# A change to a kernel

A Trainium2 kernel in raw Bass. Each change is traced through the code before it is run; then its result is given, and at the end why.

## The inputs

From the reference program:

~~~python
kernel_name = 'mk_gnn_preln_d1_gnn_r8_3e21d9'
~~~

The reference program's inputs, by name, type and shape:

~~~text
x: float32 [12500, 256]
src: int32 [212500]
dst: int32 [212500]
edge_attr_64: float32 [212500, 64]
edge_weight: float32 [212500]
L0_gnn_w1: float32 [64, 256]
L0_gnn_b1: float32 [256]
L0_gnn_w2: float32 [256, 256]
L0_gnn_b2: float32 [256]
L0_gnn_ln_w: float32 [256]
L0_gnn_ln_b: float32 [256]
L0_gnn_wq: float32 [256, 256]
L0_gnn_bq: float32 [256]
L0_gnn_wk: float32 [256, 256]
L0_gnn_bk: float32 [256]
L0_gnn_wv: float32 [256, 256]
L0_gnn_bv: float32 [256]
L0_gnn_wo: float32 [256, 256]
L0_gnn_bo: float32 [256]
L0_gnn_gate: float32 [1]
~~~

## The kernel

This version passes the check below. Parts that the changes do not touch are left out, as marked.

~~~python
from contextlib import ExitStack
import concourse.bass as bass
from concourse import mybir
F32 = mybir.dt.float32
BF16 = mybir.dt.bfloat16
I16 = mybir.dt.int16
I32 = mybir.dt.int32
ALU = mybir.AluOpType
ACT = mybir.ActivationFunctionType
AX_X = mybir.AxisListType.X
P = 128
N = 12500
E = 212500
H = 256
NH, HD = 8, 32
NRBF = 64
EPS = 1e-5
BUCKETS = -(-N // P)
NPAD = BUCKETS * P
# ... lines 20 to 23 left out
GC = 8
GROUPS = -(-(COLS + 1) // GC)
CPAD = GROUPS * GC
# ... lines 27 to 35 left out
QB = 4
# ... lines 37 to 40 left out
NB = 9
# ... lines 42 to 44 left out
UNIT = 2 * P
USHIFT = 8
DEPTH = 8
UNITS = -(-((E + BUCKETS * (UNIT - 1)) // UNIT) // DEPTH) * DEPTH
SLOTS = UNITS * UNIT
FULL = E // UNIT
REC = H + 4
R_CUT, R_DST, R_LOC = H, H + 1, H + 2
TAB = 3 * H
ZROWS = 16
# ... lines 55 to 64 stand in the diff
    queries = nc.dram_tensor("query_table", [NPAD, H], F32).ap()
    base = nc.dram_tensor("x_plus_h", [NPAD, H], F32).ap()
    with ExitStack() as ctx:
        def sb(name, shape, dt, stack=ctx):
            return stack.enter_context(nc.sbuf_tensor(name, shape, dt))
        def sem(name):
            return ctx.enter_context(nc.semaphore(name))
# ... lines 72 to 86 stand in the diff
        def ps(name, shape, dt=F32):
            return st.enter_context(nc.psum_tensor(name, shape, dt))
        bucket = sb("bucket", [P, CPAD], BF16)
        meta = sb("meta", [P, CPAD, 4])
        pos = sb("pos", [P, CPAD])
        eq = sb("eq", [P, 7, TMAX], BF16)
        ids = sb("ids", [P, IDS])
        tri_f = sb("tri_f", [P, P])
# ... lines 95 to 101 left out
        last_piece = sb("last_piece", [BUCKETS, ZPIECES], I32)
        both = sb("both", [P, VBUCKETS // 2])
        both_i = sb("both_i", [P, VBUCKETS // 2], I32)
        odd_i = sb("odd_i", [P, VBUCKETS // 2], I32)
# ... lines 106 to 108 left out
        units_i = sb("units_i", [P, BUCKETS], I32)
# ... lines 110 to 128 left out
        rows = sb("rows", [P, RING, GC, REC])
        slot_i = sb("slot_i", [P, RING, GC], I32)
# ... lines 131 to 139 left out
        kvx = sb("kvx", [P, NB, TAB])
        qf = sb("qf", [P, NB, H])
        xnT = sb("xnT", [P, 2, P])
        early = kvx[:].rearrange("p t f -> p (t f)")
# ... lines 144 to 146 left out
        dst_i = qf[:].rearrange("p t f -> p (t f)")[:, 0:CPAD].bitcast(I32)
# ... lines 148 to 154 left out
        pair = rows[:, 1].rearrange("p c f -> p (c f)")[:, 0:CPAD // 2].bitcast(BF16)
# ... lines 156 to 191 left out
        def _(sp):
# ... lines 193 to 210 left out
            def load(g, q, turned):
                if turned is not None:
                    sp.wait_ge(s["rbf_turned"], turned)
                of = rbf_v[:, g * GC:(g + 1) * GC, :] if isinstance(g, int) else rbf_v[:, bass.ds(g * GC, GC), :]
# ... lines 215 to 228 left out
        def _(pool):
# ... lines 230 to 275 left out
            def body(i, lo):
                for k in range(BODY):
                    if lo < BATCHES and k in (2, 10):
                        power(i, lo, (2, 10).index(k))
                    scatter(i * BODY + k, k)
# ... lines 281 to 285 left out
        def _(dve):
            steps = [0]
            def link(ins):
                steps[0] += 1
                ins.then_inc(s["v"], 1)
                dve.wait_ge(s["v"], steps[0])
# ... lines 292 to 330 left out
            dve.tensor_tensor_scan(end_f[:], units_f[:], zero98[:], 0.0, ALU.add, ALU.add).then_inc(s["unit_ready"], 1)
# ... lines 332 to 336 left out
            link(dve.tensor_scalar(last_unit[:], end_col[:], float(ZPIECES), -float(ZPIECES), ALU.mult, ALU.add))
            link(dve.tensor_scalar(last_unit[:], last_unit[:], 0.0, None, ALU.max))
            dve.tensor_scalar(last_piece[:], piece[0:BUCKETS, :], last_unit[:, 0:1], None, ALU.add).then_inc(s["ends_ready"], 1)
            dve.tensor_scalar(unit_no, unit_no, end_col[:, 0:1], None, ALU.is_ge).then_inc(s["unit_ready"], 1)
            def compare(b, m, chunk, nth):
                lo, hi = CHUNKS[chunk]
                if m == 0 and not (isinstance(nth, int) and nth == 0):
                    dve.wait_ge(s["settled"], nth)
                c0, T = lo * BODY * GC, (hi - lo) * BODY * GC
                dve.tensor_scalar(eq[:, m, 0:T], bucket[:, c0:c0 + T], ids[:, bass.ds(b, 1)], None, ALU.is_equal).then_inc(s["compared"], 1)
            def count_up(b, m, chunk, nth):
# ... lines 348 to 350 left out
                if not (isinstance(nth, int) and nth == 0):
                    dve.wait_ge(s["settled"], nth)
                dve.tensor_tensor_scan(cs_ps[:, 0:T], eq[:, m, 0:T], eq[:, m, 0:T], run[:, bass.ds(b, 1)], ALU.add, ALU.max).then_inc(s["scanned"], 1)
            def settle(b, m, chunk, nth):
# ... lines 355 to 357 left out
                dve.sem_inc(s["scan_waited"], 1)
                dve.copy_predicated(pos[:, c0:c0 + T], eq[:, m, 0:T].bitcast(I16), cs_ps[:, 0:T])
                dve.tensor_copy(run[:, bass.ds(b, 1)], cs_ps[:, T - 1:T]).then_inc(s["settled"], 1)
            def row_equal(n):
# ... lines 362 to 364 left out
                dve.tensor_tensor(eqT[:, n % 2], bucketT[:, n * RB:(n + 1) * RB].unsqueeze(2).to_broadcast([P, RB, BUCKETS]),
                                  ids[:, 0:BUCKETS].unsqueeze(1).to_broadcast([P, RB, BUCKETS]), ALU.is_equal).then_inc(s["row_eq"], 1)
            def row_pick(n):
                if n > 1:
                    dve.wait_ge(s["row_summed"], n - 1)
                for c in range(RB // QB):
                    dve.wait_ge(s["row_ranked"], n * (RB // QB) + c + 1)
                    of = rank_ps[c][:, 0:QB * BUCKETS].rearrange("p (r b) -> p r b", r=QB)
                    dve.tensor_tensor(prod[:, n % 2, c * QB:(c + 1) * QB], eqT[:, n % 2, c * QB:(c + 1) * QB], of, ALU.mult).then_inc(s["row_prod"], 1)
            def row_sum(n):
                dve.wait_ge(s["row_prod"], (n + 1) * (RB // QB))
                dve.tensor_reduce(posT[:, n * RB:(n + 1) * RB], prod[:, n % 2], AX_X, ALU.add).then_inc(s["row_summed"], 1)
# ... lines 377 to 382 left out
            link(dve.tensor_scalar(src_i, src_i, P - 1, None, ALU.bitwise_and))
            dve.tensor_scalar(meta[:, :, 2], src_i, 1.0, 1.0, ALU.mult, ALU.add).then_inc(s["meta_ready"], 1)
            dve.wait_ge(s["edges_loaded"], 16 * 4)
            dve.tensor_scalar(meta[:, :, 1], dst_i, 1.0, 1.0, ALU.mult, ALU.add).then_inc(s["meta_ready"], 1)
            for n in range(BLOCKS):
                row_pick(n)
                if n + 2 < BLOCKS:
                    row_equal(n + 2)
                row_sum(n)
            dve.wait_ge(s["row_counted"], BLOCKS)
# ... lines 393 to 406 stand in the diff
                for t in range(a, b):
                    dve.bn_stats(stats[:, t, :], of[:, t, :]).then_inc(s["stats_done"], 1)
                if b < n:
                    return
                before = i * (2 * NB) + h * n
                dve.wait_ge(s["stats_done"], before + n)
                dve.sem_inc(s["stats_waited"], 1)
                for t in range(n):
                    dve.bn_aggr(mv[:, h, t, :], stats[:, t, :]).then_inc(s["aggregated"], 1)
                dve.wait_ge(s["aggregated"], before + n)
                dve.tensor_scalar(ve[:, h, 0:n], mv[:, h, 0:n, 1], EPS, None, ALU.add).then_inc(s["ve_done"], 1)
            def normaliser(i, lo, h):
# ... lines 419 to 421 left out
                dve.tensor_tensor(r2[:, h, 0:n], r0[:, h, 0:n], r0[:, h, 0:n], ALU.mult).then_inc(s["small"], 1)
                dve.wait_ge(s["small"], c + 1)
                dve.tensor_tensor(r2[:, h, 0:n], r2[:, h, 0:n], ve[:, h, 0:n], ALU.mult).then_inc(s["small"], 1)
                dve.wait_ge(s["small"], c + 2)
                dve.tensor_scalar(r2[:, h, 0:n], r2[:, h, 0:n], -0.5, 1.5, ALU.mult, ALU.add).then_inc(s["small"], 1)
                dve.wait_ge(s["small"], c + 3)
                dve.tensor_tensor(rs[:, h, 0:n], r0[:, h, 0:n], r2[:, h, 0:n], ALU.mult).then_inc(s["small"], 1)
                dve.wait_ge(s["small"], c + 4)
                dve.scalar_tensor_tensor(nb[:, h, 0:n], mv[:, h, 0:n, 0], -1.0, rs[:, h, 0:n], ALU.mult, ALU.mult).then_inc(s["small"], 1)
            def prepare(i, lo, k):
# ... lines 432 to 444 left out
                if k == 10:
                    dve.tensor_tensor(xg[:, 0:n], xg[:, 0:n], hg[:, 0:n], ALU.add).then_inc(s["base_half"], 1)
                if k == 11:
                    dve.wait_ge(s["base_half"], i + 1)
                    dve.tensor_tensor(xg[:, 0:n], xg[:, 0:n], bo_b[:].unsqueeze(1).to_broadcast([P, n, H]), ALU.add).then_inc(s["base_done"], 1)
                if k == 14:
                    normaliser(i, lo, 1)
            def finish_xn(i, lo, k):
                n = tiles_of(lo - 1)
                if k == 0:
                    dve.wait_ge(s["z_done"], i * NB if lo < BATCHES else BUCKETS)
                    dve.tensor_tensor(hg[:, 0:n], hg[:, 0:n], lnw_b[:].unsqueeze(1).to_broadcast([P, n, H]), ALU.mult).then_inc(s["lnw_done"], 1)
                if k == 2:
# ... lines 458 to 460 left out
                    dve.tensor_tensor(kvx[:, 0:n, 2 * H:3 * H], hg[:, 0:n], lnb_b[:].unsqueeze(1).to_broadcast([P, n, H]), ALU.add).then_inc(s["xn_done"], 1)
# ... lines 462 to 469 left out
            def body(i, lo):
# ... lines 471 to 502 left out
        def _(pe):
# ... lines 504 to 511 left out
            HU = UNITS // 2
# ... lines 513 to 536 left out
            def turn(g, k, i, final):
                pe.wait_ge(rbf_loaded[k % RING], 16 * (GROUPS // RING + 1) if final else (i * (BODY // RING) + k // RING) * 16 + 16)
                if not (isinstance(g, int) and g == 0):
                    pe.wait_ge(s["rT_out"], g)
                for c in range(4):
                    m = pe.transpose(rT_ps[:, c * P:(c + 1) * P], rbf_in[:, k % RING, c * P:(c + 1) * P], ident[:])
                m.then_inc(s["rbf_turned"], 1)
            def hidden(g, k, c):
# ... lines 545 to 548 left out
                for h in range(2):
                    half = slice(h * NRBF, (h + 1) * NRBF)
# ... lines 551 to 590 left out
            def body(i, lo):
                end = lo == BODIES - 1
                for k in range(BODY):
                    g = i * BODY + k
                    t = TILE_SLOTS.index(k) if 1 <= lo <= BATCHES and k in TILE_SLOTS[:tiles_of(lo - 1)] else None
                    more, more2 = not (end and k + 1 >= BODY), not (end and k + 2 >= BODY)
                    if more:
                        hidden(g + 1, k + 1, 0)
                    filters(g, k, 0)
                    filters(g, k, 1)
                    if more:
                        hidden(g + 1, k + 1, 1)
                    if more2:
                        turn(g + 2, k + 2, i, end and k + 2 == BODY - 1)
                    if t is not None:
                        node_turn(i, lo, t)
                    filters(g, k, 2)
                    filters(g, k, 3)
                    if t is not None:
                        node_tables(i, lo, t)
            bodies(pe, body)
        @block.scalar
        def _(act):
# ... lines 614 to 640 left out
            def evacuate(g, k):
                act.wait_ge(s["rbf_turned"], g + 1)
                if not (isinstance(g, int) and g < 2):
                    act.wait_ge(s["hid_done"], g * 2 - 2)
                act.activation(rT[:, k % 2, :], rT_ps[:], ACT.Copy).then_inc(s["rT_out"], 1)
# ... lines 646 to 658 left out
            def prepare(i, lo, k):
# ... lines 660 to 664 left out
                if k in (6, 7):
                    for t in range(0, 5) if k == 6 else range(5, n):
                        act.activation(hg[:, t, :], xg[:, t, :], ACT.Relu, bias=nb[:, 0, t:t + 1], scale=rs[:, 0, t:t + 1]).then_inc(s["h_done"], 1)
                if k == 12:
                    act.wait_ge(s["base_done"], i + 1)
                    to = base[bass.ds(i * (NB * P), n * P), :].rearrange("(t p) f -> p t f", p=P)
                    act.dma_start(to, xg[:, 0:n, :]).then_inc(s["base_stored"], 16)
# ... lines 672 to 676 left out
                if k in (14, 15):
                    for t in range(0, 5) if k == 14 else range(5, n):
                        act.activation(hg[:, t, :], hg[:, t, :], ACT.Identity, bias=nb[:, 1, t:t + 1], scale=rs[:, 1, t:t + 1]).then_inc(s["z_done"], 1)
            def store(i, lo):
                n = tiles_of(lo - 1)
                c = i * NB if lo < BATCHES else BUCKETS
                to = bass.ds((i - 1) * (NB * P), n * P)
                act.wait_ge(s["kv_out"], c)
                act.dma_start(table[to, :].rearrange("(t p) f -> p t f", p=P), kvx[:, 0:n, :]).then_inc(s["table_stored"], 16)
                act.wait_ge(s["q_out"], c)
                act.dma_start(queries[to, :].rearrange("(t p) f -> p t f", p=P), qf[:, 0:n, :]).then_inc(s["q_stored"], 16)
            evacuate(0, 0)
            silu(0, 0, 0)
            silu(0, 0, 1)
            evacuate(1, 1)
            settled = (0, BUCKETS, 2 * BUCKETS, 2 * BUCKETS + 100, 2 * BUCKETS + 200)
            def body(i, lo):
                end = lo == BODIES - 1
                for c, (begun, _) in enumerate(CHUNKS):
                    if lo == begun and c == 0:
                        act.wait_ge(s["first_placed"], 1)
                    elif lo == begun:
                        act.wait_ge(s["settled"], settled[c])
                for k in range(BODY):
                    g = i * BODY + k
                    t = TILE_SLOTS.index(k) if 1 <= lo <= BATCHES and k in TILE_SLOTS[:tiles_of(lo - 1)] else None
                    more, more2 = not (end and k + 1 >= BODY), not (end and k + 2 >= BODY)
                    if more:
                        silu(g + 1, k + 1, 0)
                    place(g, k, i, lo)
                    if more:
                        silu(g + 1, k + 1, 1)
                    if more2:
                        evacuate(g + 2, k + 2)
                    if t is not None:
                        act.wait_ge(s["xnt_ps"], (i - 1) * NB + t + 1)
                        act.activation(xnT[:].rearrange("p k e -> p (k e)"), tq_ps[:, 0:H], ACT.Copy).then_inc(s["xnt_sb"], 1)
                    if lo < BATCHES:
                        prepare(i, lo, k)
                    if k == BODY - 1 and 1 <= lo <= BATCHES:
                        store(i, lo)
            bodies(act, body)
# ... lines 719 to 985 stand in the diff
        def sb(name, shape, dt=F32):
            return st.enter_context(nc.sbuf_tensor(name, shape, dt))
        def ps(name, shape, dt=F32):
            return st.enter_context(nc.psum_tensor(name, shape, dt))
        ag = sb("fag", [P, 2, NG, H])
        agT = sb("fagT", [P, 2, 2, P])
        bs = sb("fbase", [P, 2, NG, H])
        ot = sb("fout", [P, 2, NG, H])
        t_ps = [ps(f"ft_ps{k}", [P, 4, P]) for k in range(2)]
        o_ps = [ps(f"fo_ps{k}", [P, 512]) for k in range(2)]
        s = {n: sem("f_" + n) for n in ("copied", "turned", "turned_out", "projected", "summed")}
        base_in = [sem(f"f_base_in{k}") for k in range(2)]
        stored = [sem(f"f_stored{k}") for k in range(2)]
        base_v = base.rearrange("(g t p) f -> g p t f", t=NG, p=P)
        out_v = out[0:(NGROUPS - 1) * NG * P, :].rearrange("(g t p) f -> g p t f", t=NG, p=P)
        PAIRS = NGROUPS // 2
        block = st.enter_context(nc.Block())
        def pairs(eng, body):
            for q in range(2):
                body(q, q, 0, True, False)
            with eng.Fori(1, PAIRS - 1) as i:
                for q in range(2):
                    body(i * 2 + q, q, i, False, False)
            for q in range(2):
                body(NGROUPS - 2 + q, q, PAIRS - 1, False, True)
        @block.sync
        def _(sp):
            def store(g, q):
                sp.wait_ge(s["summed"], g * NG + NG)
                to = out_v[g] if isinstance(g, int) else out_v[bass.ds(g, 1)].rearrange("a p t f -> p (a t) f")
                sp.dma_start(to, ot[:, q]).then_inc(stored[q], 16)
            def group(g, q, i, first, last):
                if not first:
                    store(g - 2, q)
                of = base_v[g] if isinstance(g, int) else base_v[bass.ds(g, 1)].rearrange("a p t f -> p (a t) f")
                sp.dma_start(bs[:, q], of).then_inc(base_in[q], 16)
            pairs(sp, group)
            store(NGROUPS - 2, 0)
            sp.wait_ge(s["summed"], BUCKETS)
            whole = (BUCKETS - 1) * P
            sp.dma_start(out[(NGROUPS - 1) * NG * P:whole, :].rearrange("(t p) f -> p t f", p=P), ot[:, 1, 0:NG - 1, :]).then_inc(stored[1], 16)
            sp.dma_start(out[whole:N, :], ot[0:LAST_ROWS, 1, NG - 1, :]).then_inc(stored[1], 16)
            sp.wait_ge(stored[0], 16 * PAIRS)
            sp.wait_ge(stored[1], 16 * (PAIRS + 1))
        @block.scalar
        def _(act):
            def group(g, q, i, first, last):
                for t in range(NG):
                    b = (q * NG + t) % 2
                    act.wait_ge(s["turned"], g * NG + t + 1)
                    if not (first and q * NG + t < 2):
                        act.wait_ge(s["projected"], g * NG + t - 1)
                    act.activation(agT[:, b], t_ps[b][:, 0:2, :], ACT.Copy).then_inc(s["turned_out"], 1)
            pairs(act, group)
        @block.tensor
        def _(pe):
# ... lines 1042 to 1067 left out
        def _(dve):
            def copy(g, q, first):
                if not first:
                    dve.wait_ge(s["turned"], g * NG - NG)
                of = aggr[:, g * NG:(g + 1) * NG, :] if isinstance(g, int) else aggr[:, bass.ds(g * NG, NG), :]
# ... lines 1073 to 1104 left out
~~~

## The check

Each version is built for the chip and then run in the instruction-level simulator with its race detector on. The run must end, and the outputs must be finite and agree with the reference within bounds. A version can fail by a data race, a semaphore race, a deadlock, NaN or inf, wrong values, a read of memory that it has not written, or a refusal by the build. The simulator fills memory that was never written with NaN and refuses most reads of bytes that still belong to an earlier tile. The race detector takes semaphore waits and drains, with what follows from them, as order. Queue order serves between TensorE's matmuls and transposes, except in the row-tile case below; on another engine it does not order a compute instruction's write after an earlier compute instruction's read, whatever the distance. It also counts as data races, when nothing orders them, two engines on one PSUM bank and 32-partition quadrant, reads included; two matmuls from different row tiles of one tiling mode into one bank and quadrant; and two Pool instructions in which different Q7 cores both read or both write the same 16 partitions, the cores being counted from each operand's start partition. A wait on an engine's compute instruction covers its earlier compute instructions. Most reads of SBUF or PSUM bytes last written under another tensor's name are refused, padding included.

## Change 1, to the kernel above

~~~diff
--- before.py
+++ after.py
@@ -55,10 +55,13 @@
 ZPIECES = UNIT // ZROWS
 KVDEPTH = 4
 MDEPTH = 4
-LAG = 3
-QLAG = 2
+RP = DEPTH // 2
+QLAG = 1
 NG = 7
 NGROUPS = BUCKETS // NG
+QC = 7
+QCHUNKS = BUCKETS // QC
+QAHEAD = 4
 def build(nc, x, src, dst, rbf, weight, w1, b1, w2, b2, ln_w, ln_b, wq, bq, wk, bk, wv, bv, wo, bo, gate, out):
     recs = nc.dram_tensor("records", [SLOTS, REC], F32).ap()
     table = nc.dram_tensor("kvx_table", [NPAD, TAB], F32).ap()
@@ -72,15 +75,14 @@
         ident = sb("ident", [P, P], F32)
         iota1 = sb("iota1", [P, P], F32)
         wos = sb("wos", [P, 2, H], F32)
-        unit_bucket = sb("unit_bucket", [1, UNITS + DEPTH], I32)
-        lagged_bucket = sb("lagged_bucket", [1, UNITS + 2 * DEPTH], I32)
+        unit_table = sb("unit_table", [1, 2 * (UNITS + 4 + DEPTH)], I32)
         prep(nc, sem, x, src, dst, rbf, weight, w1, b1, w2, b2, ln_w, ln_b, wq, bq, wk, bk, wv, bv, wo, bo,
-             gate, recs, table, queries, base, ident, iota1, wos, unit_bucket, lagged_bucket)
+             gate, recs, table, queries, base, ident, iota1, wos, unit_table)
         aggr = sb("aggr", [P, BUCKETS + QLAG, H], F32)
-        edges(nc, sem, recs, table, queries, ident, iota1, unit_bucket, lagged_bucket, aggr)
+        edges(nc, sem, recs, table, queries, ident, iota1, unit_table, aggr)
         finish(nc, sem, base, out, ident, wos, aggr)
 def prep(nc, sem, x, src, dst, rbf, weight, w1, b1, w2, b2, ln_w, ln_b, wq, bq, wk, bk, wv, bv, wo, bo,
-         gate, recs, table, queries, base, ident, iota1, wos, unit_bucket, lagged_bucket):
+         gate, recs, table, queries, base, ident, iota1, wos, unit_table):
     with ExitStack() as st:
         def sb(name, shape, dt=F32):
             return st.enter_context(nc.sbuf_tensor(name, shape, dt))
@@ -393,14 +395,15 @@
             link(dve.tensor_tensor(run[:, 0:BUCKETS], run[:, 0:BUCKETS], cs_ps[:, 2 * P:2 * P + BUCKETS], ALU.add))
             dve.wait_ge(s["row_turned"], 1)
             dve.tensor_copy(pos[:, 0:P], w_ps[1][:, 0, 0:P]).then_inc(s["first_placed"], 1)
+            of_unit = unit_table[:].rearrange("o (u a) -> o u a", a=2)
             HU = UNITS // 2
             dve.wait_ge(s["units_found"], 1)
             for k, of in enumerate((kv_ps, tq_ps)):
-                dve.tensor_scalar(unit_bucket[:, k * HU:(k + 1) * HU], of[0:1, 0:HU], float(BUCKETS - 1), None, ALU.min)
-                dve.tensor_scalar(lagged_bucket[:, LAG + k * HU:LAG + (k + 1) * HU], of[0:1, 0:HU], float(BUCKETS - 1), None, ALU.min)
-            dve.memset(lagged_bucket[:, 0:LAG], 0)
-            dve.memset(unit_bucket[:, UNITS:], 0)
-            dve.memset(lagged_bucket[:, LAG + UNITS:], 0).then_inc(s["unit_ready"], 1)
+                dve.tensor_scalar(of_unit[:, 4 + k * HU:4 + (k + 1) * HU, 0], of[0:1, 0:HU], float(BUCKETS - 1), None, ALU.min)
+            dve.memset(of_unit[:, 0:4, 0], 0)
+            link(dve.memset(of_unit[:, 4 + UNITS:, 0], 0))
+            dve.tensor_scalar(of_unit[:, 4:, 1], of_unit[:, 4:, 0], 1, None, ALU.bitwise_and)
+            dve.memset(of_unit[:, 0:4, 1], 1).then_inc(s["unit_ready"], 1)
             dve.wait_ge(s["params_loaded"], NPAR)
             def statistics(of, i, lo, h, a, b):
                 n = tiles_of(lo)
@@ -719,267 +722,298 @@
             act.wait_ge(s["base_stored"], 16 * BATCHES)
             act.wait_ge(s["table_stored"], 16 * BATCHES)
             act.wait_ge(s["q_stored"], 16 * BATCHES)
-def edges(nc, sem, recs, table, queries, ident, iota1, unit_bucket, lagged_bucket, aggr):
+def edges(nc, sem, recs, table, queries, ident, iota1, unit_table, aggr):
     with ExitStack() as st:
         def sb(name, shape, dt=F32):
             return st.enter_context(nc.sbuf_tensor(name, shape, dt))
         def ps(name, shape, dt=F32):
             return st.enter_context(nc.psum_tensor(name, shape, dt))
-        rec = sb("urec", [P, DEPTH, 2, REC])
-        dst_i = sb("udst", [P, DEPTH, 2], I32)
-        zrow = sb("uzero", [P, H])
-        kvx = sb("ukvx", [P, DEPTH, 2, TAB])
+        rec = sb("urec", [P, RP, 4, REC])
+        dst_i = sb("udst", [P, RP, 4], I32)
+        kvx = sb("ukvx", [P, RP, 4, TAB])
         iota_bf = sb("uiota_bf", [P, P], BF16)
-        ohb = sb("uonehot_bf", [P, DEPTH, 2, P], BF16)
         ident_bf = sb("uident_bf", [P, P], BF16)
-        oh = sb("uonehot", [P, DEPTH, 2, P])
-        ohc = sb("uonehot_cut", [P, DEPTH, 2, P])
-        ohT = sb("uonehotT", [P, 2, 2, P])
-        sc = sb("uscores", [P, 2, 2, NH])
-        mx = sb("umax", [P, 2, 2])
-        ex = sb("uexp", [P, 2, 2, NH])
-        sm = sb("usum", [P, 2, 2])
-        rc = sb("urecip", [P, 2, 2])
-        turn_ps = [ps(f"turn_ps{k}", [P, 4, P], BF16) for k in range(2)]
-        q_ps = [ps(f"uq_ps{k}", [P, 2, H]) for k in range(2)]
-        attn_ps = [ps(f"attn_ps{k}", [P, 512]) for k in range(2)]
-        ag_ps = [ps(f"ag_ps{k}", [P, 512]) for k in range(2)]
+        zeros_bf = sb("uzeros_bf", [P, H], BF16)
+        ohb = sb("uonehot_bf", [P, RP, 4, P], BF16)
+        ohc = sb("uonehot_cut", [P, RP, 4, P])
+        oh = sb("uonehot_share", [P, 2, 4, P])
+        ohT = sb("uonehotT", [P, 2, 4, P])
+        sc = sb("uscores", [P, 2, 4, NH])
+        mx = sb("umax", [P, 2, 4])
+        ex = sb("uexp", [P, 2, 4, NH])
+        sm = sb("usum", [P, 2, 4])
+        rc = sb("urecip", [P, 2, 4])
+        turn_ps = [ps(f"turn_ps{k}", [P, 8, P], BF16) for k in range(2)]
+        q_ps = [ps(f"uq_ps{k}", [P, 4, H]) for k in range(2)]
+        ag_ps = ps("ag_ps", [P, 2, 512])
         s = {n: sem("u_" + n) for n in (
-            "zeroed", "narrow", "blank", "dst_ready", "dst_waited", "onehot_ready", "cut_ready", "turned", "ohT_ready", "qe_done",
-            "qk_done", "phys_done", "scored", "weighted", "max_done", "exp_ready", "recip_done", "attn_ready",
-            "av_done", "ag_done", "ag_added")}
-        rec_in = [sem(f"u_rec_in{k}") for k in range(DEPTH)]
-        q_in = [sem(f"u_q_in{k}") for k in range(2)]
-        kvx_in = [sem(f"u_kvx_in{k}") for k in range(DEPTH)]
-        TURNS = UNITS // DEPTH
-        GATHER_AHEAD, SELECT_AHEAD, TURN_AHEAD = 5, 4, 2
-        rec_v = recs.rearrange("(u p j) f -> u p j f", p=P, j=2)
+            "zeroed", "narrow", "blank", "dst_ready", "dst_waited", "onehot_ready", "cut_ready", "share_ready", "turned", "ohT_ready", "qe_done",
+            "qk_done", "phys_done", "scored", "weighted", "max_done", "exp_ready", "recip_done",
+            "av_done", "ag_waited", "ag_done", "ag_added", "q_waited")}
+        rec_in = [sem(f"u_rec_in{k}") for k in range(RP)]
+        q_in = sem("u_q_in")
+        kvx_in = [sem(f"u_kvx_in{k}") for k in range(RP)]
+        PAIRS = UNITS // 2
+        TURNS = PAIRS // RP
+        GATHER_AHEAD, SELECT_AHEAD, TURN_AHEAD, QUERY_AHEAD, SUM_BEHIND, KEEP_BEHIND = 3, 3, 2, 1, 1, 2
+        ASKING = QCHUNKS - QAHEAD
+        rec_v = recs.rearrange("(v a p j) f -> v p a (j f)", a=2, p=P, j=2)
         q_v = queries.rearrange("(b p) f -> p b f", p=P)
-        def turns(eng, body):
-            for k in range(DEPTH):
+        def turns(eng, body, asking=None):
+            for k in range(RP):
                 body(k, k, 0, True, False)
-            with eng.Fori(1, TURNS - 1) as i:
-                for k in range(DEPTH):
-                    body(i * DEPTH + k, k, i, False, False)
-            for k in range(DEPTH):
-                body((TURNS - 1) * DEPTH + k, k, TURNS - 1, False, True)
-        def ahead(fn, n, u, k, i, first, last):
-            if not (last and k + n >= DEPTH):
-                fn(u + n, (k + n) % DEPTH, i + (k + n) // DEPTH, first and k + n < DEPTH)
-        def behind(fn, n, u, k, i, first):
+            begin = 1
+            if asking is not None:
+                with eng.Fori(1, ASKING) as i:
+                    for k in range(RP):
+                        asking(i, k)
+                        body(i * RP + k, k, i, False, False)
+                begin = ASKING
+                asking(ASKING, None)
+            with eng.Fori(begin, TURNS - 1) as i:
+                for k in range(RP):
+                    body(i * RP + k, k, i, False, False)
+            for k in range(RP):
+                body((TURNS - 1) * RP + k, k, TURNS - 1, False, True)
+        def ahead(fn, n, v, k, i, first, last):
+            if not (last and k + n >= RP):
+                fn(v + n, (k + n) % RP, i + (k + n) // RP, first and k + n < RP)
+        def behind(fn, n, v, k, i, first):
             if not (first and k < n):
-                fn(u - n, (k - n) % DEPTH, i - (k < n), first)
+                fn(v - n, (k - n) % RP, i - (k < n), first)
+        def load_table(engine, at, n):
+            _, values = nc.values_load_multi_w_load_instructions(
+                unit_table[0:1, at:at + 2 * n] if isinstance(at, int) else unit_table[0:1, bass.ds(at, 2 * n)],
+                engines=[engine], min_val=0, max_val=BUCKETS - 1,
+                skip_runtime_bounds_check_because="bucket numbers were clamped to the last bucket where they were written, and the other entries are their lowest bits")
+            sides = [nc.s_assert_within(v, 0, 1, skip_runtime_bounds_check_because="the table holds the lowest bit of a bucket") for v in values[1::2]]
+            return values[0::2], sides
         block = st.enter_context(nc.Block())
         @block.sync
         def _(sp):
-            sp.dma_start(aggr[:, QLAG:QLAG + DEPTH, :], q_v[:, 0:DEPTH, :]).then_inc(q_in[0], 16)
-            def unit(u, k, i, first, last):
+            sp.dma_start(aggr[:, QLAG:QLAG + QC, :], q_v[:, 0:QC, :]).then_inc(q_in, 16)
+            def ask(i, k):
+                if k == 0:
+                    sp.wait_ge(q_in, i * 16 + 32)
+                    sp.dma_start(aggr[:, bass.ds(i * QC + (QLAG + QAHEAD * QC), QC), :], q_v[:, bass.ds(i * QC + QAHEAD * QC, QC), :]).then_inc(q_in, 16)
+            def pair(v, k, i, first, last):
                 if not first:
-                    sp.wait_ge(s["phys_done"], u - (DEPTH - 1))
-                    sp.wait_ge(s["weighted"], u - (DEPTH - 1))
-                    sp.wait_ge(s["cut_ready"], u - (DEPTH - 1))
-                sp.dma_start(rec[:, k], rec_v[u] if isinstance(u, int) else rec_v[bass.ds(u, 1)].rearrange("a p j f -> p (a j) f")).then_inc(rec_in[k], 16)
-                if first and k == DEPTH - 1:
-                    sp.dma_start(aggr[:, QLAG + DEPTH:QLAG + BUCKETS, :], q_v[:, DEPTH:BUCKETS, :]).then_inc(q_in[1], 16)
-            turns(sp, unit)
+                    sp.wait_ge(s["phys_done"], v - (RP - 1))
+                    sp.wait_ge(s["weighted"], v - (RP - 1))
+                    sp.wait_ge(s["cut_ready"], v - (RP - 1))
+                of = rec_v[v] if isinstance(v, int) else rec_v[bass.ds(v, 1)].rearrange("o p a f -> p (o a) f")
+                sp.dma_start(rec[:, k].rearrange("p (a j) f -> p a (j f)", a=2), of).then_inc(rec_in[k], 16)
+                if first and k == RP - 1:
+                    sp.wait_ge(q_in, 16)
+                    sp.dma_start(aggr[:, QLAG + QC:QLAG + QAHEAD * QC, :], q_v[:, QC:QAHEAD * QC, :]).then_inc(q_in, 16)
+                    sp.wait_ge(q_in, 32)
+                    sp.dma_start(aggr[:, QLAG + QAHEAD * QC:QLAG + (QAHEAD + 1) * QC, :], q_v[:, QAHEAD * QC:(QAHEAD + 1) * QC, :]).then_inc(q_in, 16)
+            turns(sp, pair, ask)
         @block.gpsimd
         def _(pool):
-            def gather(u, k, i, first):
-                if not first:
-                    pool.wait_ge(s["ag_done"], u - (DEPTH - 1))
-                pool.wait_ge(s["dst_ready"], u + 1)
+            def gather(v, k, i, first):
+                if first:
+                    pool.wait_ge(s["blank"], v + 1)
+                else:
+                    pool.wait_ge(s["ag_done"], v - (RP - 1))
+                pool.wait_ge(s["dst_ready"], v + 1)
                 pool.sem_inc(s["dst_waited"], 1)
-                for j in range(2):
+                for j in range(4):
                     pool.indirect_dma_start(kvx[:, k, j, :], None, table,
                                             bass.IndirectOffsetOnAxis(ap=dst_i[:, k, j:j + 1], axis=0),
                                             bounds_check=NPAD - 1, oob_is_err=False).then_inc(kvx_in[k], 16)
-            pool.memset(kvx[:], 0.0).then_inc(s["blank"], 1)
-            pool.wait_ge(s["blank"], 1)
             for k in range(GATHER_AHEAD):
                 gather(k, k, 0, True)
-            def unit(u, k, i, first, last):
-                ahead(gather, GATHER_AHEAD, u, k, i, first, last)
-            turns(pool, unit)
+            def pair(v, k, i, first, last):
+                ahead(gather, GATHER_AHEAD, v, k, i, first, last)
+            turns(pool, pair)
         @block.scalar
         def _(act):
-            def destinations(u, k, i, first):
+            def destinations(v, k, i, first):
                 act.wait_ge(rec_in[k], i * 16 + 16)
                 act.activation(dst_i[:, k, :], rec[:, k, :, R_DST], ACT.Copy, bias=-1.0).then_inc(s["dst_ready"], 1)
-            def evacuate(u, k, i, first):
-                act.wait_ge(s["turned"], u + 1)
+            def evacuate(v, k, i, first):
+                act.wait_ge(s["turned"], v + 1)
                 if not (first and k < 2):
-                    act.wait_ge(s["qe_done"], u - 1)
-                act.activation(ohT[:, k % 2], turn_ps[k % 2][:, 0:2, :], ACT.Copy).then_inc(s["ohT_ready"], 1)
-            def cut_off(u, k, i, first):
-                act.wait_ge(s["onehot_ready"], u + 1)
+                    act.wait_ge(s["qe_done"], v - 1)
+                act.activation(ohT[:, k % 2], turn_ps[k % 2][:, 0:4, :], ACT.Copy).then_inc(s["ohT_ready"], 1)
+            def cut_off(v, k, i, first):
+                act.wait_ge(rec_in[k], i * 16 + 16)
+                act.wait_ge(s["onehot_ready"], v + 1)
                 if not first:
-                    act.wait_ge(s["ag_done"], u - (DEPTH - 1))
-                act.activation(oh[:, k], ohb[:, k], ACT.Copy)
-                for j in range(2):
+                    act.wait_ge(s["ag_done"], v - (RP - 1))
+                for j in range(4):
                     m = act.activation(ohc[:, k, j, :], ohb[:, k, j, :], ACT.Copy, scale=rec[:, k, j, R_CUT:R_CUT + 1])
                 m.then_inc(s["cut_ready"], 1)
-            def exponent(u, k, i, first):
+            def share(v, k, i, first):
+                act.wait_ge(s["recip_done"], v + 1)
+                if not (first and k < 2):
+                    act.wait_ge(s["ag_done"], v - 1)
+                for j in range(4):
+                    m = act.activation(oh[:, k % 2, j, :], ohb[:, k, j, :], ACT.Copy, scale=rc[:, k % 2, j:j + 1])
+                m.then_inc(s["share_ready"], 1)
+            def exponent(v, k, i, first):
                 q = k % 2
-                act.wait_ge(s["max_done"], u + 1)
+                act.wait_ge(s["max_done"], v + 1)
                 if not (first and k < 2):
-                    act.wait_ge(s["attn_ready"], u - 1)
-                for j in range(2):
+                    act.wait_ge(s["av_done"], v - 1)
+                for j in range(4):
                     m = act.activation(ex[:, q, j, :], sc[:, q, j, :], ACT.Exp, bias=mx[:, q, j:j + 1], accum_out=sm[:, q, j:j + 1])
                 m.then_inc(s["exp_ready"], 1)
-            def keep(u, k, b):
-                if isinstance(u, int) and u == 0:
-                    act.wait_ge(s["zeroed"], 1)
-                else:
-                    act.wait_ge(s["ag_added"], u)
-                act.activation(aggr[:, bass.ds(b + 1, 1), :].rearrange("p a f -> p (a f)"), zrow[:], ACT.Copy)
-                act.wait_ge(s["ag_done"], u + 1)
-                act.activation(aggr[:, bass.ds(b, 1), :].rearrange("p a f -> p (a f)"), ag_ps[k % 2][:, 0:H], ACT.Copy).then_inc(s["ag_added"], 1)
+            def keep(v, buckets, sides):
+                act.wait_ge(s["ag_done"], v + 1)
+                for b, side in zip(buckets, sides):
+                    m = act.activation(aggr[:, bass.ds(b, 1), :].rearrange("p a f -> p (a f)"),
+                                       ag_ps[:, bass.ds(side, 1), 0:H].rearrange("p a f -> p (a f)"), ACT.Copy)
+                m.then_inc(s["ag_added"], 1)
             for k in range(GATHER_AHEAD):
                 destinations(k, k, 0, True)
-            bucket_of = [None] * DEPTH
             for k in range(TURN_AHEAD):
                 evacuate(k, k, 0, True)
-                cut_off(k, k, 0, True)
-            def unit(u, k, i, first, last):
-                if k == 0:
-                    _, bucket_of[:] = nc.values_load_multi_w_load_instructions(
-                        lagged_bucket[0:1, 0:DEPTH] if first else lagged_bucket[0:1, bass.ds(u, DEPTH)],
-                        engines=[mybir.EngineType.Activation], min_val=0, max_val=BUCKETS - 1,
-                        skip_runtime_bounds_check_because="the table was clamped to the last bucket where it was written")
-                ahead(evacuate, TURN_AHEAD, u, k, i, first, last)
-                ahead(cut_off, TURN_AHEAD, u, k, i, first, last)
-                ahead(destinations, GATHER_AHEAD, u, k, i, first, last)
-                exponent(u, k, i, first)
-                if not (first and k < LAG):
-                    keep(u - LAG, k - LAG, bucket_of[k])
-            turns(act, unit)
-            _, rest = nc.values_load_multi_w_load_instructions(lagged_bucket[0:1, UNITS:UNITS + DEPTH], engines=[mybir.EngineType.Activation], min_val=0, max_val=BUCKETS - 1,
-                        skip_runtime_bounds_check_because="the table was clamped to the last bucket where it was written")
-            for n in range(LAG):
-                keep(UNITS - LAG + n, DEPTH - LAG + n, rest[n])
+            of = [None, None]
+            def pair(v, k, i, first, last):
+                if k == 0 and not first:
+                    of[:] = load_table(mybir.EngineType.Activation, i * (4 * RP), 2 * RP)
+                elif k == KEEP_BEHIND and first:
+                    of[:] = load_table(mybir.EngineType.Activation, 4 * KEEP_BEHIND, 4)
+                if not (first and k < KEEP_BEHIND):
+                    at = 2 * (k - KEEP_BEHIND) if first else 2 * k
+                    keep(v - KEEP_BEHIND, of[0][at:at + 2], of[1][at:at + 2])
+                cut_off(v, k, i, first)
+                behind(share, 1, v, k, i, first)
+                ahead(evacuate, TURN_AHEAD, v, k, i, first, last)
+                ahead(destinations, GATHER_AHEAD, v, k, i, first, last)
+                exponent(v, k, i, first)
+            turns(act, pair)
+            share(PAIRS - 1, RP - 1, TURNS - 1, False)
+            of[:] = load_table(mybir.EngineType.Activation, 2 * UNITS, 4)
+            keep(PAIRS - 2, of[0][0:2], of[1][0:2])
+            keep(PAIRS - 1, of[0][2:4], of[1][2:4])
         @block.tensor
         def _(pe):
-            def turn(u, k, i, first):
-                pe.wait_ge(s["onehot_ready"], u + 1)
+            def turn(v, k, i, first):
+                pe.wait_ge(s["onehot_ready"], v + 1)
                 if not (first and k < 2):
-                    pe.wait_ge(s["ohT_ready"], u - 1)
-                for j in range(2):
+                    pe.wait_ge(s["ohT_ready"], v - 1)
+                for j in range(4):
                     m = pe.transpose(turn_ps[k % 2][:, j, :], ohb[:, k, j, :], ident_bf[:])
                 m.then_inc(s["turned"], 1)
-            def query(u, k, b, first):
-                pe.wait_ge(s["ohT_ready"], u + 1)
-                if k == 0:
-                    pe.wait_ge(q_in[0 if first else 1], 16)
+            def query(v, k, buckets, first, kept):
+                pe.wait_ge(s["ohT_ready"], v + 1)
                 if not (first and k < 2):
-                    pe.wait_ge(s["qk_done"], u - 1)
-                for j in range(2):
-                    m = pe.matmul(q_ps[k % 2][:, j, :], ohT[:, k % 2, j, :], aggr[:, bass.ds(b + QLAG, 1), :].rearrange("p a f -> p (a f)"), start=(j == 0), stop=True, skip_group_check=True)
+                    pe.wait_ge(s["qk_done"], v - 1)
+                for j in range(4):
+                    if j == 3 and kept is not None:
+                        pe.wait_ge(s["ag_added"], kept)
+                        pe.sem_inc(s["ag_waited"], 1)
+                    m = pe.matmul(q_ps[k % 2][:, j, :], ohT[:, k % 2, j, :], aggr[:, bass.ds(buckets[j // 2] + QLAG, 1), :].rearrange("p a f -> p (a f)"),
+                                  start=(j % 2 == 0), stop=True, skip_group_check=True)
                 m.then_inc(s["qe_done"], 1)
-            def aggregate(u, k, b, begin):
-                pe.wait_ge(s["cut_ready"], u + 1)
-                pe.wait_ge(s["phys_done"], u + 1)
-                if not (begin and k < 2):
-                    pe.wait_ge(s["ag_added"], u - 1)
-                for j in range(2):
-                    pe.matmul(ag_ps[k % 2][:, 0:H], ohc[:, k, j, :], kvx[:, k, j, 2 * H:3 * H], start=(j == 0), stop=False)
-                pe.wait_ge(s["av_done"], u + 1)
-                for j in range(2):
-                    pe.matmul(ag_ps[k % 2][:, 0:H], oh[:, k, j, :], kvx[:, k, j, H:2 * H], start=False, stop=False)
-                if begin and k == 0:
-                    pe.wait_ge(s["zeroed"], 1)
-                else:
-                    pe.wait_ge(s["ag_added"], u)
-                pe.matmul(ag_ps[k % 2][:, 0:H], ident[:], aggr[:, bass.ds(b, 1), :].rearrange("p a f -> p (a f)"), start=False, stop=True).then_inc(s["ag_done"], 1)
+            def aggregate(v, k, before, sides):
+                to = [ag_ps[:, bass.ds(side, 1), 0:H].rearrange("p a f -> p (a f)") for side in sides]
+                for a, other in enumerate((before, sides[0])):
+                    pe.matmul(ag_ps[:, bass.ds(1 - other, 1), 0:H].rearrange("p a f -> p (a f)"), zeros_bf[:, 0:P], zeros_bf[:], start=True, stop=True, skip_group_check=True)
+                    if a == 0:
+                        pe.wait_ge(s["cut_ready"], v + 1)
+                        pe.wait_ge(s["phys_done"], v + 1)
+                    for j in range(2):
+                        pe.matmul(to[a], ohc[:, k, 2 * a + j, :], kvx[:, k, 2 * a + j, 2 * H:3 * H], start=False, stop=False, skip_group_check=True)
+                pe.wait_ge(s["share_ready"], v + 1)
+                pe.wait_ge(s["av_done"], v + 1)
+                for a in range(2):
+                    for j in range(2):
+                        m = pe.matmul(to[a], oh[:, k % 2, 2 * a + j, :], kvx[:, k, 2 * a + j, H:2 * H], start=False, stop=(j == 1), skip_group_check=True)
+                m.then_inc(s["ag_done"], 1)
+            pe.wait_ge(s["zeroed"], 1)
             for k in range(TURN_AHEAD):
                 turn(k, k, 0, True)
-            query(0, 0, 0, True)
-            near = [None] * (DEPTH + LAG + 1)
-            def unit(u, k, i, first, last):
-                ahead(turn, TURN_AHEAD, u, k, i, first, last)
+            pe.wait_ge(q_in, 16)
+            bucket, side = load_table(mybir.EngineType.PE, 4 * 2, 2)
+            query(0, 0, bucket, True, None)
+            near = [None, None]
+            def pair(v, k, i, first, last):
                 if k == 0:
-                    _, near[:] = nc.values_load_multi_w_load_instructions(
-                        lagged_bucket[0:1, 0:DEPTH + LAG + 1] if first else lagged_bucket[0:1, bass.ds(u, DEPTH + LAG + 1)],
-                        engines=[mybir.EngineType.PE], min_val=0, max_val=BUCKETS - 1,
-                        skip_runtime_bounds_check_because="the table was clamped to the last bucket where it was written")
-                if not (last and k + 1 >= DEPTH):
-                    query(u + 1, (k + 1) % DEPTH, near[k + LAG + 1], first and k + 1 < DEPTH)
-                if not (first and k < LAG):
-                    aggregate(u - LAG, (k - LAG) % DEPTH, near[k], first)
-            turns(pe, unit)
-            _, rest = nc.values_load_multi_w_load_instructions(lagged_bucket[0:1, UNITS:UNITS + DEPTH], engines=[mybir.EngineType.PE], min_val=0, max_val=BUCKETS - 1,
-                        skip_runtime_bounds_check_because="the table was clamped to the last bucket where it was written")
-            for n in range(LAG):
-                aggregate(UNITS - LAG + n, DEPTH - LAG + n, rest[n], False)
+                    near[:] = load_table(mybir.EngineType.PE, 2 if first else i * (4 * RP) + 2, 2 * RP + 5)
+                if first and k == 2:
+                    pe.wait_ge(q_in, 32)
+                bucket, side = near
+                ahead(turn, TURN_AHEAD, v, k, i, first, last)
+                if not (last and k + QUERY_AHEAD >= RP):
+                    query(v + 1, (k + 1) % RP, bucket[2 * k + 5:2 * k + 7], first and k + 1 < RP, None if first and k < 2 else v - 1)
+                else:
+                    pe.wait_ge(s["ag_added"], v - 1)
+                if not (first and k < SUM_BEHIND):
+                    aggregate(v - 1, (k - 1) % RP, side[2 * k], side[2 * k + 1:2 * k + 3])
+            def asked(i, k):
+                if k == 0:
+                    pe.wait_ge(q_in, i * 16 + 32)
+                    pe.sem_inc(s["q_waited"], 1)
+                elif k is None:
+                    pe.wait_ge(q_in, ASKING * 16 + 32)
+                    pe.sem_inc(s["q_waited"], 1)
+            turns(pe, pair, asked)
+            _, side = load_table(mybir.EngineType.PE, 2 * UNITS + 2, 3)
+            pe.wait_ge(s["ag_added"], PAIRS - 1)
+            aggregate(PAIRS - 1, RP - 1, side[0], side[1:3])
         @block.vector
         def _(dve):
-            dve.memset(zrow[:], 0.0)
-            dve.memset(aggr[:, 0:QLAG, :], 0.0).then_inc(s["zeroed"], 1)
-            def select(u, k, i, first):
+            dve.memset(zeros_bf[:], 0.0).then_inc(s["zeroed"], 1)
+            def select(v, k, i, first):
                 dve.wait_ge(rec_in[k], i * 16 + 16)
                 if not first:
-                    dve.wait_ge(s["cut_ready"], u - (DEPTH - 1))
-                    dve.wait_ge(s["turned"], u - (DEPTH - 1))
-                for j in range(2):
+                    dve.wait_ge(s["cut_ready"], v - (RP - 1))
+                    dve.wait_ge(s["share_ready"], v - (RP - 1))
+                    dve.wait_ge(s["turned"], v - (RP - 1))
+                for j in range(4):
                     m = dve.tensor_scalar(ohb[:, k, j, :], iota_bf[:], rec[:, k, j, R_LOC:R_LOC + 1], None, ALU.is_equal)
                 m.then_inc(s["onehot_ready"], 1)
-            def query_key(u, k, i, first):
+            def query_key(v, k, i, first):
+                dve.wait_ge(s["qe_done"], v + 1)
+                dve.wait_ge(kvx_in[k], i * 64 + 64)
+                dve.tensor_tensor(kvx[:, k, :, 0:H], q_ps[k % 2][:], kvx[:, k, :, 0:H], ALU.mult).then_inc(s["qk_done"], 1)
+            def physical(v, k, i, first):
+                dve.tensor_tensor(kvx[:, k, :, 2 * H:3 * H], rec[:, k, :, 0:H], kvx[:, k, :, 2 * H:3 * H], ALU.mult).then_inc(s["phys_done"], 1)
+            def score(v, k, i, first):
+                dve.wait_ge(s["qk_done"], v + 1)
+                if not (first and k < 2):
+                    dve.wait_ge(s["exp_ready"], v - 1)
+                dve.tensor_reduce(sc[:, k % 2], kvx[:, k, :, 0:H].rearrange("p j (h d) -> p j h d", h=NH), AX_X, ALU.add).then_inc(s["scored"], 1)
+            def weigh(v, k, i, first):
                 q = k % 2
-                dve.wait_ge(s["qe_done"], u + 1)
-                dve.wait_ge(kvx_in[k], i * 32 + 32)
-                dve.tensor_tensor(kvx[:, k, :, 0:H], q_ps[q][:], kvx[:, k, :, 0:H], ALU.mult).then_inc(s["qk_done"], 1)
-            def physical(u, k, i, first):
-                dve.tensor_tensor(kvx[:, k, :, 2 * H:3 * H], rec[:, k, :, 0:H], kvx[:, k, :, 2 * H:3 * H], ALU.mult).then_inc(s["phys_done"], 1)
-            def score(u, k, i, first):
+                dve.wait_ge(s["scored"], v + 1)
+                dve.scalar_tensor_tensor(sc[:, q], sc[:, q], float(HD) ** -0.5, rec[:, k, :, R_CUT:R_CUT + 1].to_broadcast([P, 4, NH]), ALU.mult, ALU.mult).then_inc(s["weighted"], 1)
+            def maximum(v, k, i, first):
                 q = k % 2
-                dve.wait_ge(s["qk_done"], u + 1)
+                dve.wait_ge(s["weighted"], v + 1)
+                dve.tensor_reduce(mx[:, q], sc[:, q], AX_X, ALU.max, negate=True).then_inc(s["max_done"], 1)
+            def invert(v, k, i, first):
+                q = k % 2
+                dve.wait_ge(s["exp_ready"], v + 1)
                 if not (first and k < 2):
-                    dve.wait_ge(s["exp_ready"], u - 1)
-                dve.tensor_reduce(sc[:, q], kvx[:, k, :, 0:H].rearrange("p j (h d) -> p j h d", h=NH), AX_X, ALU.add).then_inc(s["scored"], 1)
-            def weigh(u, k, i, first):
-                q = k % 2
-                dve.wait_ge(s["scored"], u + 1)
-                dve.scalar_tensor_tensor(sc[:, q], sc[:, q], float(HD) ** -0.5, rec[:, k, :, R_CUT:R_CUT + 1].to_broadcast([P, 2, NH]), ALU.mult, ALU.mult).then_inc(s["weighted"], 1)
-            def maximum(u, k, i, first):
-                q = k % 2
-                dve.wait_ge(s["weighted"], u + 1)
-                dve.tensor_reduce(mx[:, q], sc[:, q], AX_X, ALU.max, negate=True).then_inc(s["max_done"], 1)
-            def invert(u, k, i, first):
-                q = k % 2
-                dve.wait_ge(s["exp_ready"], u + 1)
+                    dve.wait_ge(s["share_ready"], v - 1)
                 dve.reciprocal(rc[:, q], sm[:, q]).then_inc(s["recip_done"], 1)
-            def normalise(u, k, i, first):
-                q = k % 2
-                dve.wait_ge(s["recip_done"], u + 1)
-                if not (first and k < 2):
-                    dve.wait_ge(s["av_done"], u - 1)
-                dve.tensor_tensor(attn_ps[q][:, 0:2 * NH].rearrange("p (j h) -> p j h", j=2), ex[:, q],
-                                  rc[:, q].unsqueeze(2).to_broadcast([P, 2, NH]), ALU.mult).then_inc(s["attn_ready"], 1)
-            def attend(u, k, i, first):
-                q = k % 2
-                dve.wait_ge(s["attn_ready"], u + 1)
-                dve.tensor_tensor(kvx[:, k, :, H:2 * H].rearrange("p j (h d) -> p j h d", h=NH),
-                                  kvx[:, k, :, H:2 * H].rearrange("p j (h d) -> p j h d", h=NH),
-                                  attn_ps[q][:, 0:2 * NH].rearrange("p (j h) -> p j h", j=2).unsqueeze(3).to_broadcast([P, 2, NH, HD]), ALU.mult).then_inc(s["av_done"], 1)
+            def attend(v, k, i, first):
+                v_rows = kvx[:, k, :, H:2 * H].rearrange("p j (h d) -> p j h d", h=NH)
+                dve.tensor_tensor(v_rows, v_rows, ex[:, k % 2].unsqueeze(3).to_broadcast([P, 4, NH, HD]), ALU.mult).then_inc(s["av_done"], 1)
+            for k in range(RP):
+                dve.memset(kvx[:, k], 0.0).then_inc(s["blank"], 1)
             dve.tensor_copy(ident_bf[:], ident[:]).then_inc(s["narrow"], 1)
             dve.tensor_copy(iota_bf[:], iota1[:]).then_inc(s["narrow"], 1)
             dve.wait_ge(s["narrow"], 2)
             for k in range(SELECT_AHEAD):
                 select(k, k, 0, True)
-            def unit(u, k, i, first, last):
-                query_key(u, k, i, first)
-                physical(u, k, i, first)
-                ahead(select, SELECT_AHEAD, u, k, i, first, last)
-                score(u, k, i, first)
-                behind(invert, 1, u, k, i, first)
-                weigh(u, k, i, first)
-                behind(normalise, 1, u, k, i, first)
-                maximum(u, k, i, first)
-                behind(attend, 1, u, k, i, first)
-            turns(dve, unit)
-            U = UNITS
-            before = (U - 1, DEPTH - 1, TURNS - 1, False)
+            def pair(v, k, i, first, last):
+                query_key(v, k, i, first)
+                behind(invert, 1, v, k, i, first)
+                score(v, k, i, first)
+                behind(attend, 1, v, k, i, first)
+                weigh(v, k, i, first)
+                physical(v, k, i, first)
+                maximum(v, k, i, first)
+                ahead(select, SELECT_AHEAD, v, k, i, first, last)
+            turns(dve, pair)
+            before = (PAIRS - 1, RP - 1, TURNS - 1, False)
             invert(*before)
-            normalise(*before)
             attend(*before)
 def finish(nc, sem, base, out, ident, wos, aggr):
     with ExitStack() as st:
~~~

### Trace

1. Hunks in order.
- Constants: LAG is gone, QLAG goes from 2 to 1, and RP=4, QC=7, QCHUNKS=14 and QAHEAD=4 are new.
- Allocation: one `unit_table` of (bucket, parity) entries replaces two tables. `aggr` has 99 rows.
- prep DVE: fills the table; one more `link`.
- edges: works on pairs of units. `rec`, `kvx`, `ohb` and `ohc` have 4 slots, and `oh`, `ohT`, `sc`, `mx`, `ex`, `sm`, `rc` have 2. PSUM holds `turn_ps` x2, `q_ps` x2 and `ag_ps` with two banks. SP loads queries in chunks, ACT has `share` and a new `keep`, PE sums in PSUM across units, and DVE loses `normalise`.

2. Sizes. (212500+24990)//256 = 927, so UNITS=928, PAIRS=464, TURNS=116. The table has 2*(928+12)=1880 int32 = 7520 bytes. The two old tables took 3744+3776 = 7520 bytes, so prep does not grow. Edges: aggr 101376, rec 16640, kvx 49152, ohb 4096, ohc 8192, oh 4096, ohT 4096, small tiles about 1.7 KB, constants 3072, table 7520. That is about 200 KB (in thousands) against about 212,800 usable bytes. PSUM: turn 2 + q 2*2 + ag 2 = 8 banks, exactly full.

3. Table contents. Entries 4..931 are the clamped buckets and both ends get 0. The `link` wait covers the earlier DVE writes before `bitwise_and` reads column 0. The last memset writes parity 1 in entries 0..3, which the `4:` write does not touch. All entries are written.

4. Table indices. PE at k=0 loads from entry 8i+1, 13 entries. Unit n sits at entry n+4. For `aggregate(v-1)` in the first turn the units are 2v-2 and 2v-1, indices 2k+1 and 2k+2, with the previous one at 2k; these are the slices used. `query(v+1)` needs indices 2k+5 and 2k+6, at most 12. The last turn ends at entry 933 < 940. The PE tail loads entry 929, which is unit 925. ACT loads entry 8i and pair v-2 starts at entry 2v, index 2k. Its first load at entry 4 serves k=2,3, and its tail entry 928 is unit 924. All agree.

5. Does the PSUM sum survive a bucket change? Before each unit, a zero matmul with `start=True` clears bank `1 - other`, where other is the parity of the previous unit. Unit 0: before=1, so bank 0 is zeroed and bucket 0 adds there. Unit 1: bank 1 is zeroed. When parity changes, the target has just been zeroed; when it stays, only the idle bank is. A change at a=1 leaves bank sides[0] intact for the later `share` matmuls. `first_mm` clears the bits of its own bank only, as the Trainium skill's PSUM page states, so the live sum keeps its bits. A bucket with no unit would break the parity, but a bucket averages about 2170 edges.

6. Is a finished bank read before it is zeroed? `aggregate(v-1)` follows the wait `ag_added >= v-1` in `query(v+1)`, so keeps 0..v-2 are done. Pair 1 needs none; pair 2 waits for 1. The last pair has the else branch, and the tail waits for PAIRS-1. `keep(v)` waits `ag_done >= v+1` and PE does not write again before `ag_added` reaches v+1. No bank conflict.

7. Query storage. Bucket b's query lies in row b+1 and its result in row b. A query of pair v+1 or later reads above the row being kept. The old reader of row b is bucket b-1, whose queries PE finished before that `ag_done`. DMA counts: 16, 32, 48 in the first turn, then ask i=1..9 raises it to 192. PE waits i*16+32, finally 192. SP waits for each count before the next DMA, so no two fill one wait. Turn 1 has 35 buckets loaded and needs units up to 17; later turns add 7 buckets for 8 units with a large lead.

8. Slot reuse.
- `ohb`: `select` waits cut, share and turned at v-3, all three readers.
- `rc`: `invert` waits share v-1.
- `ex`, `sm`: `exponent` waits av_done v-1, and `attend` follows `invert`.
- `oh`: `share` waits ag_done v-1.
- `sc`, `mx`: `score` waits exp_ready v-1.
- `kvx`: gather waits ag_done v-3, and 4 DMAs give i*64+64.
- `dst_i`: the next write needs rec_in, whose DMA needed phys_done, which needed kvx_in.
- `rec`: phys, weighted and cut cover every reader, `destinations` being earlier on ACT than `cut_off`.
- First gathers wait `blank >= v+1`.

9. Deadlock. At pair v, DVE `select(v+3)` needs share(v-1), which ACT issues in pair v after `keep(v-2)`. That keep needs `aggregate(v-2)` in PE pair v-1, which needs share(v-2) and attend(v-2), both from round v-1. `query(v)` there needs `keep(v-3)`, first in ACT pair v-1. `evacuate(v+1)` needs `turn(v+1)` from PE pair v-1. Every edge points to earlier work.

10. Arithmetic. 1/sum moves from the attention to the one-hot row scale, the same product per edge. `q_ps` starts at j=0 and j=2, one per bank, so j=1 and j=3 overwrite cleared columns. Record order v,a,p,j maps to the old unit order.

11. Does `keep` race with itself? Both ACT copies of a pair usually write the same `aggr` row from the same bank, with no wait between them. The values are identical. The stated detector rule denies queue order to a write after a read; it does not name two in-order writes. The old `keep` did wait on its own `ag_added`, which leaves a real doubt. Successive keeps are ordered through PE. The doubt stays open; the Trainium skill says that ScalarE's queue is strict FIFO.

12. Builder risk: PE now holds 26 loaded values, and PSUM outputs have runtime bank offsets. Nothing printed shows a limit.

13. Forecast: no certain fault emerges. The riskiest access is the re-zeroing of an `ag_ps` bank, closed by `pe.wait_ge(s["ag_added"], kept)`. The remaining doubt is the double write in `keep`, a possible data race. A pass is more likely.

Verdict before the run: it passes the check (chance of passing: 66 in 100).

### Result

The version failed with a data race.

~~~text
RaceCondition: Single-core race (core 0)
WRITE(aggr) without proper synchronization with prior op WRITE(aggr) which is Activation instruction #1864, but this WRITE is only synchronized with Activation instructions through #1857.
Prior Instruction I-20258 : ACT Activation out=[dt.float32@aggr_set:R[Activation_tmp_20256][[25344, 128], [1, 256]]] in=[dt.float32@ag_ps_set:R[Activation_tmp_20250][[1024, 128], [1, 256]], 0, 1, 0] func=ActivationFunctionType.Copy 
Current Instruction I-20271 : ACT Activation out=[dt.float32@aggr_set:R[Activation_tmp_20269][[25344, 128], [1, 256]]] in=[dt.float32@ag_ps_set:R[Activation_tmp_20263][[1024, 128], [1, 256]], 0, 1, 0] func=ActivationFunctionType.Copy  update:S[u_ag_added]++1
~~~

## Trying a fix

Step 11 found it. I-20258, Activation #1864, is the first copy of `keep`; I-20271, with `u_ag_added`, is the second. Both write one `aggr` row when a pair stays in one bucket, and the second is synchronized only through #1857. It needs a wait on the first copy.

~~~diff
--- before.py
+++ after.py
@@ -750,5 +750,5 @@
             "zeroed", "narrow", "blank", "dst_ready", "dst_waited", "onehot_ready", "cut_ready", "share_ready", "turned", "ohT_ready", "qe_done",
             "qk_done", "phys_done", "scored", "weighted", "max_done", "exp_ready", "recip_done",
-            "av_done", "ag_waited", "ag_done", "ag_added", "q_waited")}
+            "av_done", "ag_waited", "ag_done", "first_kept", "ag_added", "q_waited")}
         rec_in = [sem(f"u_rec_in{k}") for k in range(RP)]
         q_in = sem("u_q_in")
@@ -863,8 +863,9 @@
             def keep(v, buckets, sides):
                 act.wait_ge(s["ag_done"], v + 1)
-                for b, side in zip(buckets, sides):
-                    m = act.activation(aggr[:, bass.ds(b, 1), :].rearrange("p a f -> p (a f)"),
-                                       ag_ps[:, bass.ds(side, 1), 0:H].rearrange("p a f -> p (a f)"), ACT.Copy)
-                m.then_inc(s["ag_added"], 1)
+                for a, (b, side) in enumerate(zip(buckets, sides)):
+                    if a == 1:
+                        act.wait_ge(s["first_kept"], v + 1)
+                    act.activation(aggr[:, bass.ds(b, 1), :].rearrange("p a f -> p (a f)"),
+                                   ag_ps[:, bass.ds(side, 1), 0:H].rearrange("p a f -> p (a f)"), ACT.Copy).then_inc(s["first_kept" if a == 0 else "ag_added"], 1)
             for k in range(GATHER_AHEAD):
                 destinations(k, k, 0, True)
~~~

The first copy of `keep(v)` raises `first_kept` to v+1 and the second waits for that count, so the two writes are ordered. The next pair is already ordered through `ag_added`, PE and `ag_done`. The wait needs only an earlier ACT copy, so no deadlock arises. One semaphore is added while the change removed more in `edges`. The remaining risk is a later fault that the stop hid. Chance of passing: 80 in 100.

The patched version passed the check.

The pass confirms that the missing order between the two copies of `keep` was the reported fault; the patched version was not run on a chip. It cures it with a real completion wait and keeps the pairwise sums. ACT now completes the first copy before the second even when a pair spans two buckets, where the rows differ and no order is needed. No other printed place shows the slip.

## Why change 1 failed

The check takes semaphore waits and drains as order, and it grants queue order between TensorE's matmuls and transposes, except in the row-tile case. An ACT write to bytes that an earlier ACT write covers therefore needs a wait or a drain that orders the two. Before the change, each `keep` copied one unit and waited for `ag_added` of the unit before.

A chip would likely not be harmed. Both units' sums are finished before `keep`, and equal buckets give equal sides, so the copies write identical values. The Trainium skill's TensorE page calls ACT strict FIFO.

The trace in hindsight. Step 11 found the exact pair and left it as "a real doubt", and step 13 then forecast a pass. The step weighed that the printed rule names a write after an earlier read and not two in-order writes. The check's words on waits and drains, and its grant of queue order between TensorE's matmuls and transposes, gave the stronger reading.

The old `keep` pointed there too. Its `act.wait_ge(s["ag_added"], u)` came before the next unit's writes. The new `keep` waits on `ag_done`, which covers earlier pairs but cannot cover its own first copy.

"The values are identical" bears on harm to a chip, not on the detector. A bucket averages about 2168 edges, or roughly 8.5 units of 256, so an overlap was close to certain within the first pairs. That doubt should have outranked the rest. The sizes, table indices and query counts in steps 2, 4 and 7 recount correctly.

To carry over. When a change makes an engine other than TensorE write runtime-indexed bytes more than once, check whether the indices can be equal and whether a semaphore wait or a drain, or what follows from one, orders the writes. Equal values and queue order do not satisfy this race detector.
